# A change to a kernel

A Trainium2 kernel in raw Bass. Each change is traced through the code before it is run; then its result is given, and at the end why.

## The inputs

From the reference program:

~~~python
kernel_name = 'mk_adaln_attn_ffn_d1_seqx_r2_8c72aa'
~~~

The reference program's inputs, by name, type and shape:

~~~text
x: float32 [2, 2048, 512]
cond_1024: float32 [2, 512]
L0_cond_conv_b: float32 [512]
L0_cond_Wp: float32 [512, 128]
L0_cond_bp: float32 [128]
L0_cond_Ws: float32 [512, 64]
L0_cond_bs: float32 [64]
L0_cond_A_log: float32 [64]
L0_cond_dt_log: float32 [64]
L0_cond_Wo: float32 [64, 512]
L0_cond_bo: float32 [512]
L0_attn_ln_g: float32 [512]
L0_attn_ln_b: float32 [512]
L0_attn_W_in: float32 [512, 2048]
L0_attn_conv_w: float32 [1024, 1, 4]
L0_attn_conv_b: float32 [1024]
L0_attn_W_b: float32 [1024, 16]
L0_attn_W_c: float32 [1024, 16]
L0_attn_W_delta: float32 [1024, 1024]
L0_attn_b_delta: float32 [1024]
L0_attn_log_A: float32 [1024, 16]
L0_attn_Dp: float32 [1024]
L0_attn_W_out: float32 [1024, 512]
L0_cond2_base_layer: float32 [512, 512]
L0_cond2_w1: float32 [512, 512]
L0_cond2_b1: float32 [512]
L0_cond2_w2: float32 [512, 8192]
L0_cond2_b2: float32 [8192]
L0_cond2_ln_g: float32 [512]
L0_cond2_ln_b: float32 [512]
L0_ffn_w1: float32 [2048, 512]
L0_ffn_b1: float32 [2048]
L0_ffn_w2: float32 [512, 2048]
L0_ffn_b2: float32 [512]
~~~

## The kernel

This version passes the check below. Parts that the changes do not touch are left out, as marked.

~~~python
from contextlib import ExitStack
import concourse.bass as bass
from concourse import mybir
ALU = mybir.AluOpType
ACT = mybir.ActivationFunctionType
F32 = mybir.dt.float32
BF16 = mybir.dt.bfloat16
AX = mybir.AxisListType
P = 128
B, L, D = 2, 2048, 512
T = 256
NBLK = B * L // T
NT = T // P
KD = D // P
# ... lines 15 to 22 left out
F = 2048
KF = F // P
RANK = 8
EPS = 1e-5
MAGIC = 12582912.0
CAP = 2.0 ** 40
V_TAP, V_CONVB, V_BP, V_BS, V_ALOG, V_DTLOG = 0, 8, 12, 13, 14, 15
V_LNG, V_LNB, V_CW, V_CB, V_BD, V_DP, V_LOGA = 16, 20, 24, 56, 64, 72, 80
# ... lines 31 to 41 left out
    bank = BANK[job]
    if isinstance(k, int):
        return sum(len(jobs_of(i, bank)) for i in range(-1, k)) + jobs_of(k, bank).index(job)
# ... lines 45 to 47 left out
def wait(eng, sem, value):
    if isinstance(value, int) and value <= 0:
        return
    eng.wait_ge(sem, value)
def scan_phase(nc, V, big, s_big, vec, xT_in, w_p, w_s, w_o, w_in, w_bc, w_delta, w_out, f_w1, f_w2, c2_w1, c2_w2,
               lr_dram, x2_dram):
    ctx = ExitStack()
    with ctx:
        def sb(name, shape, dt=F32):
            return ctx.enter_context(nc.sbuf_tensor(name, shape, dt))
# ... lines 58 to 64 left out
        Wo = sb("Wo", [N0 + 1, D])
# ... lines 66 to 68 left out
        Wout = sb("Wout", [P, ND, D])
        nA = sb("nA", [P, ND, NS])
        ident = sb("ident", [P, P])
# ... lines 72 to 89 left out
        xn = xbr_buf[:, 0:NT * D].rearrange("p (a d) -> p a d", a=NT)
# ... lines 91 to 101 left out
        x2row = sb("x2row", [P, D])
# ... lines 103 to 110 left out
        xw = xbr_buf[0:2, 0:2 * D].rearrange("p (s c) -> p s c", s=2)
# ... lines 112 to 175 left out
        def run_steps(eng, step):
            step(-1, 1, True, False, False)
            step(0, 0, True, False, True)
            with eng.Fori(0, (NBLK - 2) // 2) as i:
                step(2 * i + 1, 1, True, True, True)
                step(2 * i + 2, 0, True, True, True)
            step(NBLK - 1, 1, False, True, True)
            step(NBLK, 0, False, True, False)
        def delta_ready(eng, k, dt):
            eng.wait_ge(s_delta, 4 * k + dt // 2 + 1)
# ... lines 186 to 189 left out
        def _(sp):
# ... lines 191 to 199 left out
            def step(k, par, front, back, scan):
# ... lines 201 to 255 left out
            step(-1, 1, True, False, False)
            step(0, 0, True, False, True)
            with sp.Fori(0, (NBLK - 4) // 2) as i:
                step(2 * i + 1, 1, True, True, True)
                step(2 * i + 2, 0, True, True, True)
            step(NBLK - 3, 1, True, True, True)
            step(NBLK - 2, 0, True, True, True)
            step(NBLK - 1, 1, False, True, True)
            step(NBLK, 0, False, True, False)
# ... lines 265 to 267 left out
        def _(pool):
            nc.gpsimd.memset(ident[:, :], 1.0).then_inc(s_zero, 1)
# ... lines 270 to 277 left out
            nc.gpsimd.affine_select(out=ident[:, :], in_=ident[:, :], compare_op=ALU.is_equal, fill=0.0,
# ... lines 279 to 283 left out
            def step(k, par, front, back, scan):
                for q in range(NQ):
                    dt, g = q // NG, q % NG
                    if front and q == 8:
                        rstd(k + 1)
                    if isinstance(k, int) and k == NBLK - 1:
                        if q == 0:
                            pool.wait_ge(full[BANK["PRJ"]], jobs_before("PRJ", k - 1) + 1)
                            nc.gpsimd.memset(ones, 1.0).then_inc(s_ones, 1)
                        if q == 5:
                            pool.wait_ge(s_cln, 4)
                            for b in range(2):
                                r = nc.gpsimd.tensor_tensor(cs[:, 1, b:b + 1], cs[:, 1, b:b + 1], half[:, 0:1],
                                                            ALU.pow)
                            r.then_inc(s_cpow, 1)
                    if not scan:
                        continue
                    if g == 0:
                        wait(pool, s_xb, 2 * k + (2 if dt >= ND // 2 else 1))
                        wait(pool, s_tr, NQ * k + NG * (dt - 2) + 1)
                        nc.gpsimd.tensor_tensor(xdp[:, dt % 2, :], xb[:, par, dt, :],
                                                V[:, V_DP + dt:V_DP + dt + 1].to_broadcast([P, T]), ALU.mult)\
                            .then_inc(s_xdp, 1)
                    pool.wait_ge(s_scan, NQ * k + q + 1)
                    h = ring[:, q % RING, :, :]
                    nc.gpsimd.tensor_tensor(carry[:, par, dt, G * g:G * g + G].rearrange("p (g o) -> p g o", o=1),
                                            h[:, :, T - 1:T], ident1, ALU.mult).then_inc(s_carry, 1)
                    if dt == 0:
                        pool.wait_ge(s_cl[g], 16 * k + 16)
                    pool.wait_ge(s_carry, NQ * k + q + 1)
                    nc.gpsimd.tensor_tensor(h, h, Cbc[:, G * g:G * g + G, :], ALU.mult).then_inc(s_hc, 1)
            run_steps(pool, step)
        @block.scalar
        def _(act):
# ... lines 318 to 320 left out
            nc.scalar.activation(sc0[0:N0, 0:2], sc0[0:N0, 0:2], ACT.Ln, bias=1.0).then_inc(s_setA, 1)
            nc.scalar.activation(nA[:, :, :].rearrange("p a b -> p (a b)"), V[:, V_LOGA:V_LOGA + ND * NS], ACT.Exp)\
                .then_inc(s_setA, 1)
            def step(k, par, front, back, scan):
# ... lines 325 to 328 left out
                def prj():
# ... lines 330 to 332 left out
                    nc.scalar.activation(e0[:, :], ps[0:N0, 0:T], ACT.Exp, bias=sc0[0:N0, 4:5]).then_inc(s_e0, 1)
                    wait(act, s_c0, 6 * n)
                    nc.scalar.activation(c0[:, :], ps[N0:P, 0:T], ACT.Tanh, bias=sc0[N0:P, 4:5]).then_inc(s_tanh, 1)
                def prj_ln():
                    act.wait_ge(s_c0, 6 * n + 1)
                    nc.scalar.activation(e0[:, :], e0[:, :], ACT.Ln, bias=1.0).then_inc(s_l0, 1)
                def wout(tt):
# ... lines 340 to 345 left out
                    nc.scalar.activation(x2row[:, :], ps[:, :], ACT.Copy).then_inc(free[BANK[job]], 1)
                def x1copy(tt):
                    ps = take(f"WO{tt}")
                    wait(act, s_delta, 4 * n)
                    nc.scalar.activation(xn[:, tt, :], ps[:, :], ACT.Copy).then_inc(free[BANK[f"WO{tt}"]], 1)
                def norm():
                    act.wait_ge(s_nrm, 2 * n + 2)
                    for tt in range(NT):
                        r = nc.scalar.activation(xn[:, tt, :], xn[:, tt, :], ACT.Identity, bias=nrm[:, 2, tt:tt + 1],
                                                 scale=nrm[:, 1, tt:tt + 1])
                    r.then_inc(s_xn, 1)
                def turn(j):
                    ps = take(f"XNT{j}")
                    for i in range(2):
                        d = 2 * j + i
                        r = nc.scalar.activation(xnT[:, d, :], ps[:, T * i:T * i + T], ACT.Identity,
                                                 bias=V[:, V_LNB + d:V_LNB + d + 1],
                                                 scale=V[:, V_LNG + d:V_LNG + d + 1])
                    r.then_inc(free[BANK[f"XNT{j}"]], 1)
                def zcopy(j):
                    ps = take(f"Z{j}")
                    if j == 0:
                        wait(act, s_gate, ND * k)
                    nc.scalar.activation(zs[:, fp, j // 2, 512 * (j % 2):512 * (j % 2) + 512], ps[:, :], ACT.Copy)\
                        .then_inc(free[BANK[f"Z{j}"]], 1)
                def xcopy(j):
# ... lines 372 to 374 left out
                    nc.scalar.activation(xbr[:, j % 2, :, 3:T + 3], ps[:, :].rearrange("p (m t) -> p m t", m=2),
                                         ACT.Copy).then_inc(s_xbr, 1)
                    for m in range(2):
                        mt = 2 * j + m
                        r = nc.scalar.activation(xb[:, fp, mt, :], ps[:, T * m:T * m + T], ACT.Identity,
                                                 bias=V[:, V_CB + mt:V_CB + mt + 1],
                                                 scale=V[:, V_CW + 4 * mt + 3:V_CW + 4 * mt + 4])
# ... lines 382 to 394 left out
                def bc():
                    ps = take("BC")
                    wait(act, s_bcw, 16 * n)
                    nc.scalar.activation(bcs[:, :], ps[0:2 * NS, 0:T], ACT.Copy).then_inc(free[BANK["BC"]], 1)
                def dexp(j, late):
# ... lines 400 to 403 left out
                    for m in range(2):
                        mt = 2 * j + m
                        bias = V[:, V_BD + mt:V_BD + mt + 1]
                        nc.scalar.activation(lnbuf[:, j % 2, T * m:T * m + T], ps[:, T * m:T * m + T], ACT.Exp,
                                             bias=bias).then_inc(s_dexp, 1)
                        r = nc.scalar.activation(delta[:, par if late else fp, mt, :], ps[:, T * m:T * m + T],
                                                 ACT.Identity, bias=bias)
                    r.then_inc(free[BANK[f"DL{j}"]], 1)
                def dln(j, late):
                    act.wait_ge(s_dmin, 4 * (k if late else n) + j + 1)
                    nc.scalar.activation(lnbuf[:, j % 2, :], lnbuf[:, j % 2, :], ACT.Ln, bias=1.0).then_inc(s_dln, 1)
                def gT(pair, gp):
                    ps = take(f"GT{pair}")
                    nc.scalar.activation(xb[:, gp, 2 * pair:2 * pair + 2, :],
                                         ps[:, :].rearrange("p (m t) -> p m t", m=2), ACT.Copy)\
                        .then_inc(free[BANK[f"GT{pair}"]], 1)
                def gelu():
                    act.wait_ge(s_h, 1)
                    for m in range(KD):
                        r = nc.scalar.activation(hT[:, m, :], work[0][:, 8 + 2 * m:8 + 2 * m + 2], ACT.Gelu,
                                                 bias=V[:, V_C2B1 + m:V_C2B1 + m + 1])
                    r.then_inc(s_hT, 1)
                def rowcopy(c):
# ... lines 427 to 431 left out
                    nc.scalar.activation(xw[:, c % 2, :], work[0][0:2, :], ACT.Copy).then_inc(s_rowcp, 1)
# ... lines 433 to 442 left out
                for q in range(NQ + 1):
# ... lines 444 to 468 left out
                    wait(act, s_scan, NQ * k + q - 1)
                    for i in range(G):
                        s = G * g + i
                        r = nc.scalar.activation(a_ps[q % 2][:, i, :], delta[:, par, dt, :], ACT.Exp,
                                                 scale=nA[:, dt, s:s + 1])
                    r.then_inc(s_a, 1)
            run_steps(act, step)
        @block.vector
        def _(dve):
# ... lines 478 to 483 left out
            dve.scalar_tensor_tensor(sc0[0:N0, 2:3], sc0[0:N0, 0:1], -1.0, sc0[0:N0, 1:2], ALU.mult, ALU.mult)\
                .then_inc(s_setD, 1)
            dve.wait_ge(s_setD, 3)
            dve.tensor_scalar(sc0[0:N0, 3:4], sc0[0:N0, 2:3], 1.0, None, ALU.add).then_inc(s_setD, 1)
            dve.wait_ge(s_ident, 1)
            dve.tensor_scalar(nA[:, :, :], nA[:, :, :], -1.0, None, ALU.mult).then_inc(s_setD, 1)
            dve.wait_ge(s_w[0], 16)
            for tap in range(2):
                for d in range(KD):
                    r = dve.tensor_scalar(Wtap[:, tap, d, :], Wp[:, d, :],
                                          V[:, V_TAP + 4 * tap + d:V_TAP + 4 * tap + d + 1], None, ALU.mult)
                r.then_inc(s_setD, 1)
            dve.wait_ge(s_biasmm, 1)
            dve.tensor_tensor(sc0[:, 4:5], work[0][:, 0:1], V[:, V_BP:V_BP + 1], ALU.add).then_inc(s_setD, 1)
            def step(k, par, front, back, scan):
# ... lines 499 to 502 left out
                def scan0():
# ... lines 504 to 506 left out
                    dve.scalar_tensor_tensor(e0[:, :], ps[0:N0, 0:T], sc0[0:N0, 4:5], e0[:, :],
                                             ALU.add, ALU.max).then_inc(s_c0, 1)
                    dve.wait_ge(s_c0, base + 2)
                    dve.scalar_tensor_tensor(st0[:, :], ps[0:N0, T:2 * T], V[0:N0, V_BS:V_BS + 1], e0[:, :],
                                             ALU.add, ALU.mult).then_inc(free[BANK["PRJ"]], 1)
                    dve.wait_ge(free[BANK["PRJ"]], jobs_before("PRJ", k) + 1)
                    dve.tensor_tensor_scan(st0[:, :], sc0[0:N0, 3:4].to_broadcast([N0, T]), st0[:, :], carry0[:, fp:fp + 1],
                                           ALU.mult, ALU.add).then_inc(s_c0, 1)
# ... lines 515 to 517 left out
                    dve.scalar_tensor_tensor(y0[0:N0, :], st0[:, :], sc0[0:N0, 1:2], c0[:, :],
                                             ALU.mult, ALU.mult).then_inc(s_c0, 1)
# ... lines 520 to 524 left out
                def stats():
# ... lines 526 to 534 left out
                    dve.tensor_scalar(nrm[:, 0, :], mv[:, :, 1], EPS, None, ALU.add).then_inc(s_stat, 1)
                def stats2():
                    dve.wait_ge(s_rstd, n + 1)
                    dve.scalar_tensor_tensor(nrm[:, 2, :], mv[:, :, 0], -1.0, nrm[:, 1, :], ALU.mult, ALU.mult)\
# ... lines 539 to 546 left out
                def conv(j):
# ... lines 548 to 552 left out
                    for c, tap in enumerate((2, 1, 0)):
                        for m in range(2):
# ... lines 555 to 557 left out
                            dve.scalar_tensor_tensor(xb[:, fp, mt, :], xbr[:, sl, m, tap:tap + T],
                                                     V[:, V_CW + 4 * mt + tap:V_CW + 4 * mt + tap + 1],
                                                     xb[:, fp, mt, :], ALU.mult, ALU.add).then_inc(s_conv, 1)
# ... lines 561 to 568 left out
                def gate(dt, kk, gp):
# ... lines 570 to 574 left out
                    dve.tensor_tensor(gbuf[:, dt % 2, :, :], yT_ps[:, :, :], zs[:, gp, :, P * dt:P * dt + P],
                                      ALU.mult).then_inc(s_gate, 1)
                def cond_norm(part):
                    def over_d(v):
                        return v.rearrange("p (a b) -> p a b", a=1).to_broadcast([P, KD, 2])
                    if part == 0:
                        dve.wait_ge(s_csum, 1)
                        dve.tensor_scalar(cs[:, 0, :], work[0][:, 0:2], 1.0 / D, None, ALU.mult).then_inc(s_cln, 1)
                        dve.wait_ge(s_cln, 1)
                        dve.tensor_tensor(ct[:, 0, :, :], cond, over_d(cs[:, 0, :]), ALU.subtract).then_inc(s_cln, 1)
                        dve.wait_ge(s_cln, 2)
                        dve.tensor_tensor(ct[:, 1, :, :], ct[:, 0, :, :], ct[:, 0, :, :], ALU.mult)\
                            .then_inc(s_cln, 1)
                    elif part == 1:
                        dve.wait_ge(s_csum, 2)
                        dve.tensor_scalar(cs[:, 1, :], work[0][:, 2:4], 1.0 / D, EPS, ALU.mult, ALU.add)\
                            .then_inc(s_cln, 1)
                    else:
                        dve.wait_ge(s_cpow, 1)
                        dve.tensor_tensor(ct[:, 1, :, :], ct[:, 0, :, :], over_d(cs[:, 1, :]), ALU.mult)\
                            .then_inc(s_cln, 1)
                        dve.wait_ge(s_cln, 5)
                        for d in range(KD):
                            dve.tensor_scalar(ct[:, 2, d, :], ct[:, 1, d, :], V[:, V_L2G + d:V_L2G + d + 1],
                                              V[:, V_L2B + d:V_L2B + d + 1], ALU.mult, ALU.add).then_inc(s_cln, 1)
                def bx(q):
                    dt, g = q // NG, q % NG
                    if g == 0:
                        delta_ready(dve, k, dt)
                        dve.wait_ge(s_xb, 2 * k + (2 if dt >= ND // 2 else 1))
                        wait(dve, s_bx, NQ * k + q)
                        dve.tensor_tensor(u_ps, delta[:, par, dt, :], xb[:, par, dt, :], ALU.mult).then_inc(s_u, 1)
                        dve.wait_ge(s_u, ND * k + dt + 1)
                    wait(dve, s_tr, NQ * k + q + 1 - RING)
                    if dt == 0:
                        dve.wait_ge(s_bl[g], 16 * k + 16)
                    dve.tensor_tensor(ring[:, q % RING, :, :],
                                      u_ps.rearrange("p (a t) -> p a t", a=1).to_broadcast([P, G, T]),
                                      Bbc[:, G * g:G * g + G, :], ALU.mult).then_inc(s_bx, 1)
                def scans(q):
# ... lines 615 to 617 left out
                    for i in range(G):
                        s = G * g + i
                        r = dve.tensor_tensor_scan(ring[:, q % RING, i, :], a_ps[q % 2][:, i, :],
                                                   ring[:, q % RING, i, :], carry[:, par, dt, s:s + 1],
                                                   ALU.mult, ALU.add)
# ... lines 623 to 648 left out
            run_steps(dve, step)
        @block.tensor
        def _(pe):
# ... lines 652 to 659 left out
            def step(k, par, front, back, scan):
# ... lines 661 to 664 left out
                def give(job):
                    wait(pe, free[BANK[job]], jobs_before(job, k))
# ... lines 667 to 690 left out
                def turn():
                    pe.wait_ge(s_xn, n + 1)
                    for j in range(2):
                        ps = give(f"XNT{j}")
                        for i in range(2):
                            for tt in range(NT):
                                d = 2 * j + i
                                r = pe.transpose(ps[:, T * i + P * tt:T * i + P * tt + P],
                                                 xn[:, tt, P * d:P * d + P], ident[:, :])
# ... lines 700 to 752 left out
                def turn_states(q, kk):
                    dt, g = q // NG, q % NG
                    if g == 0:
                        wait(pe, s_gate, ND * kk + dt)
                        pe.wait_ge(s_xdp, ND * kk + dt + 1)
                        for tt in range(NT):
                            pe.matmul(yT_ps[:, tt, :], xdp[:, dt % 2, P * tt:P * tt + P], ident[:, :],
                                      is_transpose=True, start=(tt == 0), stop=False, skip_group_check=True)
                    pe.wait_ge(s_hc, NQ * kk + q + 1)
                    for i in range(G):
                        for tt in range(NT):
                            r = pe.matmul(yT_ps[:, tt, :], ring[:, q % RING, i, P * tt:P * tt + P],
                                          ident[:, :], is_transpose=True, start=False,
                                          stop=(g == NG - 1 and i == G - 1), skip_group_check=True)
                    r.then_inc(s_tr, 1)
                def turn_gated(pair, kk):
                    ps = give(f"GT{pair}")
                    pe.wait_ge(s_gate, ND * kk + 2 * pair + 2)
                    for m in range(2):
                        for tt in range(NT):
                            r = pe.transpose(ps[:, T * m + P * tt:T * m + P * tt + P], gbuf[:, m, tt, :], ident[:, :])
# ... lines 774 to 840 left out
            run_steps(pe, step)
def ffn_phase(nc, V, big, s_big, x_in, x2_dram, lr_dram, c2_b2, base, b1, b2, out):
    ctx = ExitStack()
    with ctx:
        def sb(name, shape, dt=F32):
            return ctx.enter_context(nc.sbuf_tensor(name, shape, dt))
# ... lines 847 to 850 left out
        lay = sb("lay", [P, 2, KD, D])
        q1 = sb("q1", [P, KD, F], BF16)
        q2 = sb("q2", [P, KF, D], BF16)
        b1r = sb("b1r", [P, F])
        b2r = sb("b2r", [P, D])
        ident = sb("fident", [P, P])
# ... lines 857 to 861 left out
        with setup:
            def tb(name, shape, dt=F32):
                return setup.enter_context(nc.sbuf_tensor(name, shape, dt))
            basew = tb("basew", [P, KD, D])
            lr = tb("lr", [RANK, 2, 2, D])
            lrb = tb("lrb", [RANK, 2, D])
# ... lines 868 to 874 left out
            PART = KD * F // NPART
            @block.sync
            def _(sp):
# ... lines 878 to 881 left out
                sp.dma_start(b1r[:, :], b1.partition_broadcast(P)).then_inc(s["rows"], 16)
                sp.dma_start(b2r[:, :], b2.partition_broadcast(P)).then_inc(s["rows"], 16)
                sp.wait_ge(s["rows"], 32)
            @block.gpsimd
            def _(pool):
                nc.gpsimd.memset(ident[:, :], 1.0).then_inc(z["const"], 1)
                nc.gpsimd.memset(ones[:, :], 1.0).then_inc(z["const"], 1)
                nc.gpsimd.memset(pows[:, 0:1], -0.5).then_inc(z["const"], 1)
                nc.gpsimd.memset(pows[:, 1:2], -1.0).then_inc(z["const"], 1)
                pool.wait_ge(z["const"], 4)
                nc.gpsimd.affine_select(out=ident[:, :], in_=ident[:, :], compare_op=ALU.is_equal, fill=0.0,
                                        base=0, pattern=[[-1, P]], channel_multiplier=1).then_inc(z["sel"], 1)
                pool.wait_ge(z["sel"], 1)
                nc.gpsimd.tensor_copy(identb[:, :], ident[:, :]).then_inc(z["sel"], 1)
            @block.scalar
            def _(act):
                for i, q in enumerate((q1, q2)):
                    act.wait_ge(s_big[i], 16)
                    nc.scalar.activation(q[:, :, :].rearrange("p a b -> p (a b)"), big[i][:, :], ACT.Abs,
                                         accum_out=mq[:, i:i + 1]).then_inc(z["abs"], 1)
                for i in range(2):
                    act.wait_ge(z["q"], 3 * i + 3)
                    for c in range(NPART):
                        v = big[i][:, PART * c:PART * c + PART]
                        nc.scalar.activation(v, v, ACT.Copy, scale=mq[:, 4 + i:5 + i], bias=MAGIC)\
                            .then_inc(z["scaled"], 1)
            @block.tensor
            def _(pe):
                pe.wait_ge(z["lrb"], 2)
                for b in range(2):
                    for d in range(KD):
                        i = KD * b + d
                        if i >= 2:
                            pe.wait_ge(z["laye"], i - 1)
                        pe.matmul(psA[i % 2][:, :], lr[:, b, 0, P * d:P * d + P], lr[:, b, 1, :],
                                  start=True, stop=True).then_inc(z["lay"], 1)
                pe.wait_ge(z["const"], 4)
                for i in range(2):
                    pe.wait_ge(z["abs"], i + 1)
                    if i:
                        pe.wait_ge(z["q"], 1)
                    pe.matmul(psW[:, i:i + 1], ones[:, :], mq[:, i:i + 1], start=True, stop=True)\
                        .then_inc(z["sum"], 1)
            @block.vector
            def _(dve):
                def scales(i):
                    dve.wait_ge(z["sum"], i + 1)
                    dve.tensor_scalar(mq[:, 2 + i:3 + i], psW[:, i:i + 1], 1.0 / (D * F), EPS, ALU.mult, ALU.max)\
                        .then_inc(z["q"], 1)
                    dve.wait_ge(z["q"], 3 * i + 1)
                    dve.reciprocal(mq[:, 4 + i:5 + i], mq[:, 2 + i:3 + i]).then_inc(z["q"], 1)
                    dve.tensor_scalar(mq[:, 6 + i:7 + i], mq[:, 2 + i:3 + i], 1.0 / 127.0, None, ALU.mult)\
                        .then_inc(z["q"], 1)
                def cut(i, c):
                    n = NPART * i + c
                    v = big[i][:, PART * c:PART * c + PART]
                    dst = (q1, q2)[i][:, :, :].rearrange("p a b -> p (a b)")[:, PART * c:PART * c + PART]
                    dve.wait_ge(z["scaled"], n + 1)
                    dve.tensor_scalar(v, v, MAGIC, 1.0, ALU.subtract, ALU.min).then_inc(z["cut"], 1)
                    dve.wait_ge(z["cut"], n + 1)
                    r = dve.tensor_scalar(dst, v, -1.0, None, ALU.max)
                    if n == 2 * NPART - 1:
                        r.then_inc(z["done"], 1)
                dve.wait_ge(s["lr"], 48)
                for b in range(2):
                    dve.tensor_tensor(lr[:, b, :, :], lr[:, b, :, :], lrb[:, :, :], ALU.add).then_inc(z["lrb"], 1)
                dve.wait_ge(s["base"], 16)
                dve.wait_ge(z["sel"], 2)
                for d in range(KD):
                    r = dve.tensor_tensor(basew[:, d, P * d:P * d + P], basew[:, d, P * d:P * d + P], ident[:, :],
                                          ALU.add)
                r.then_inc(z["eye"], 1)
                dve.wait_ge(z["eye"], 1)
                for b in range(2):
                    for d in range(KD):
                        i = KD * b + d
                        dve.wait_ge(z["lay"], i + 1)
                        dve.tensor_tensor(lay[:, b, d, :], psA[i % 2][:, :], basew[:, d, :], ALU.add)\
                            .then_inc(z["laye"], 1)
                for i in range(2):
                    scales(i)
                for i in range(2):
                    for c in range(NPART):
                        cut(i, c)
# ... lines 966 to 973 stand in the diff
        qa = sb("qa", [P, D], BF16)
        qaT = sb("qaT", [P, KD, P], BF16)
        hb = sb("hb", [P, 2, F])
        ht = sb("ht", [P, F])
        qh = sb("qh", [P, F], BF16)
        qhT = sb("qhT", [P, KF, P], BF16)
        orow = sb("orow", [P, 2, D])
        m1 = sb("m1", [P, 2, 10])
        m2 = sb("m2", [P, 2, 10])
        x3_ps = pb("x3_ps", [P, D])
        h_ps = pb("h_ps", [P, F])
        o_ps = pb("o_ps", [P, D])
        t_full = pb("t_ps", [P, KD * P])
        t_ps = t_full[:, :].rearrange("p (d t) -> p d t", d=KD)
        t2_ps = t_full[:, :].bitcast(BF16).rearrange("p (d t) -> p d t", d=8)
        th_ps = pb("th_ps", [P, 8, P], BF16)
        s_lp = [sem(f"s_lp{i}") for i in range(2)]
        s_lx = [sem(f"s_lx{i}") for i in range(2)]
        s_os = [sem(f"s_os{i}") for i in range(2)]
        g = {x: sem(f"g_{x}") for x in
             ["x2", "x2b", "x2t", "x2T", "x3", "sq", "mx", "p1", "rt", "qa", "qat", "qaT", "h", "hb", "gl",
# ... lines 995 to 1006 stand in the diff
        def rows_of(t, j):
            return t[bass.ds(j, 1)].rearrange("a p d -> (a p) d")
        def dcount(j, p):
            return 8 * (j - p) + 16 if not isinstance(j, int) else 16 * (j // 2) + 16
        @block.sync
        def _(sp):
            def load(j, p):
                wait(sp, g["x2"], j - 1)
                sp.dma_start(xp[:, p, :], rows_of(x2_dram.rearrange("n t p d -> (n t) p d"), j))\
# ... lines 1016 to 1023 stand in the diff
            for j in range(3):
                load(j, j % 2)
            run_steps(sp, step)
            for p in range(2):
# ... lines 1028 to 1067 stand in the diff
                wait(pe, g["rt"], j)
                for d in range(KD):
                    r = pe.matmul(x3_ps[:, :], x2T[:, d, :], lay[:, batch, d, :], start=(d == 0), stop=(d == KD - 1))
                r.then_inc(g["x3"], 1)
            def turn_qa(j):
                pe.wait_ge(g["qa"], j + 1)
                wait(pe, g["qhT"], 2 * (j - 1))
                for d in range(KD):
                    r = pe.transpose(th_ps[:, d, :], qa[:, P * d:P * d + P], identb[:, :])
                r.then_inc(g["qat"], 1)
            def product_h(j):
                pe.wait_ge(g["qaT"], j + 1)
                wait(pe, g["hb"], j)
                for c in range(F // 512):
                    for d in range(KD):
                        r = pe.matmul(h_ps[:, 512 * c:512 * c + 512], qaT[:, d, :], q1[:, d, 512 * c:512 * c + 512],
                                      start=(d == 0), stop=(d == KD - 1))
                r.then_inc(g["h"], 1)
            def turn_qh(j):
                pe.wait_ge(g["qh"], j + 1)
                if is_tile(j + 1):
                    pe.wait_ge(g["qaT"], j + 2)
                if is_tile(j + 3):
                    pe.wait_ge(g["x2T"], j + 4)
                for half, ps in enumerate((th_ps, t2_ps)):
                    for d in range(8):
# ... lines 1094 to 1116 stand in the diff
        def _(act):
            def turn_x2(j):
                act.wait_ge(g["x2t"], j + 1)
# ... lines 1120 to 1152 stand in the diff
        def _(dve):
            def mean_square(m, width, ssum, done, j):
                dve.wait_ge(g[ssum], j + 1)
                dve.tensor_scalar(m[:, 2:3], m[:, 0:1], 1.0 / width, EPS, ALU.mult, ALU.add).then_inc(g[done], 1)
            def factors(m, smax, done, j, wi):
                base = 5 * j
                dve.wait_ge(g[done + "r"], j + 1)
                dve.wait_ge(g[smax], j + 1)
                dve.tensor_scalar(m[:, 4:5], m[:, 1:2], m[:, 3:4], 1e-5, ALU.mult, ALU.max).then_inc(g[done], 1)
                dve.wait_ge(g[done], base + 2)
                dve.reciprocal(m[:, 5:6], m[:, 4:5]).then_inc(g[done], 1)
                dve.tensor_scalar(m[:, 7:8], m[:, 4:5], mq[:, 6 + wi:7 + wi], None, ALU.mult).then_inc(g[done], 1)
# ... lines 1165 to 1213 stand in the diff
    lr_dram = nc.dram_tensor("lr_rows", (2 * RANK, 2, D), F32, kind="Internal").ap()
    with ExitStack() as ctx:
        V = ctx.enter_context(nc.sbuf_tensor("V", [P, NV], F32))
        big = [ctx.enter_context(nc.sbuf_tensor(f"big{i}", [P, KD * F], F32)) for i in range(2)]
        s_big = [ctx.enter_context(nc.semaphore(f"s_big{i}")) for i in range(2)]
        scan_phase(nc, V, big, s_big, a["vec"], a["xT"], a["w_p"], a["w_s"], a["w_o"], a["w_in"], a["w_bc"],
                   a["w_delta"], a["w_out"], a["f_w1"], a["f_w2"], a["c2_w1"], a["c2_w2"], lr_dram, x2_dram)
        ffn_phase(nc, V, big, s_big, a["x"], x2_dram, lr_dram, a["c2_b2"], a["base"], a["f_b1"], a["f_b2"],
                  a["out"])
def kernel(**inputs):
    import numpy as np
    import concourse.bacc as bacc
    from concourse.bass_utils import run_bass_kernel_spmd
    i = {k: np.asarray(v) for k, v in inputs.items()}
    def tiles(w):
        return np.ascontiguousarray(w.reshape(w.shape[0] // P, P, -1).transpose(1, 0, 2))
    def cols(v):
        v = v.reshape(-1)
        if v.size < P:
            return np.concatenate([v, np.zeros(P - v.size, v.dtype)]).reshape(P, 1)
        return v.reshape(-1, P).T
    cond = i["cond_1024"]
    vec = np.concatenate([
        cols(cond), cols(i["L0_cond_conv_b"]), cols(i["L0_cond_bp"]), cols(i["L0_cond_bs"]),
        cols(i["L0_cond_A_log"]), cols(i["L0_cond_dt_log"]), cols(i["L0_attn_ln_g"]), cols(i["L0_attn_ln_b"]),
        i["L0_attn_conv_w"].reshape(ND, P, 4).transpose(1, 0, 2).reshape(P, 4 * ND),
        cols(i["L0_attn_conv_b"]), cols(i["L0_attn_b_delta"]), cols(i["L0_attn_Dp"]),
        i["L0_attn_log_A"].reshape(ND, P, NS).transpose(1, 0, 2).reshape(P, ND * NS),
        cond.reshape(2, KD, P).transpose(2, 1, 0).reshape(P, 2 * KD),
        cols(i["L0_cond2_ln_g"]), cols(i["L0_cond2_ln_b"]), cols(i["L0_cond2_b1"])], axis=1)
    x = i["x"]
    xp = np.concatenate([np.zeros((B, 1, D), x.dtype), x], axis=1).transpose(0, 2, 1).reshape(B, KD, P, L + 1)
    xT = np.stack([xp[n % 2, :, :, (n // 2) * T:(n // 2) * T + T + 1].transpose(1, 0, 2) for n in range(NBLK)])
    by_blocks = x.reshape(B, L // T, NT, P, D).transpose(1, 0, 2, 3, 4).reshape(NBLK * NT, P, D)
    w2 = i["L0_cond2_w2"].reshape(KD, P, 2, D, RANK).transpose(2, 4, 1, 0, 3).reshape(2 * RANK, P, KD, D)
    b2 = i["L0_cond2_b2"].reshape(2, D, RANK).transpose(2, 0, 1)
    arrays = {
        "vec": vec, "xT": xT, "x": by_blocks,
        "w_p": tiles(i["L0_cond_Wp"]), "w_s": tiles(i["L0_cond_Ws"]),
        "w_o": np.concatenate([i["L0_cond_Wo"], i["L0_cond_bo"][None]]),
        "w_in": tiles(i["L0_attn_W_in"]).reshape(P, KD * 2 * DI),
        "w_bc": tiles(np.concatenate([i["L0_attn_W_b"], i["L0_attn_W_c"]], axis=1)),
        "w_delta": tiles(i["L0_attn_W_delta"]).reshape(P, ND * DI), "w_out": tiles(i["L0_attn_W_out"]),
        "c2_w1": tiles(i["L0_cond2_w1"]), "c2_w2": w2, "c2_b2": b2,
        "base": tiles(i["L0_cond2_base_layer"]),
        "f_w1": tiles(i["L0_ffn_w1"].T).reshape(P, KD * F), "f_w2": tiles(i["L0_ffn_w2"].T).reshape(P, KF * D),
        "f_b1": i["L0_ffn_b1"], "f_b2": i["L0_ffn_b2"],
    }
    arrays = {k: np.ascontiguousarray(v) for k, v in arrays.items()}
    nc = bacc.Bacc("TRN2", target_bir_lowering=False, num_devices=1)
    aps = {k: nc.dram_tensor(f"in_{k}", v.shape, mybir.dt.from_np(v.dtype), kind="ExternalInput").ap()
           for k, v in arrays.items()}
    aps["out"] = nc.dram_tensor("out_rows", (NBLK * NT, P, D), F32, kind="ExternalOutput").ap()
    build(nc, aps)
    r = run_bass_kernel_spmd(nc, [{f"in_{k}": v for k, v in arrays.items()}], core_ids=[0])
    got = r.results[0]["out_rows"]
    return got.reshape(L // T, B, NT, P, D).transpose(1, 0, 2, 3, 4).reshape(B, L, D)
~~~

## The check

Each version is built for the chip and then run in the instruction-level simulator with its race detector on. The run must end, and the outputs must be finite and agree with the reference within bounds. A version can fail by a data race, a semaphore race, a deadlock, NaN or inf, wrong values, a read of memory that it has not written, or a refusal by the build. The simulator fills memory that was never written with NaN and refuses most reads of bytes that still belong to an earlier tile.

## Change 1, to the kernel above

~~~diff
--- before.py
+++ after.py
@@ -966,8 +966,8 @@
         NTILE = B * L // P
         xp = sb("xp", [P, 2, D])
         xx = sb("xx", [P, 2, D])
-        x2 = sb("x2", [P, 2, D])
-        x2b = sb("x2b", [P, 4, D])
+        x2 = sb("x2", [P, 4, D])
+        x2b = sb("x2b", [P, 2, D])
         x2T = sb("x2T", [P, KD, P])
         junk = sb("junk", [P, F])
         rt = sb("rt", [P, D])
@@ -995,12 +995,12 @@
               "sq2", "mx2", "p2", "p1r", "p2r", "ht", "qh", "qht", "qhT", "o", "or"]}
         block = ctx.enter_context(nc.Block())
         def run_steps(eng, step):
-            for j in (-2, -1, 0, 1):
+            for j in (-3, -2, -1, 0, 1, 2):
                 step(j, j % 4)
-            with eng.Fori(0, (NTILE - 8) // 4) as i:
+            with eng.Fori(0, (NTILE - 12) // 4) as i:
                 for c in range(4):
-                    step(4 * i + (c + 2), (c + 2) % 4)
-            for j in range(NTILE - 6, NTILE):
+                    step(4 * i + (c + 3), (c + 3) % 4)
+            for j in range(NTILE - 9, NTILE):
                 step(j, j % 4)
         def is_tile(j):
             return not isinstance(j, int) or 0 <= j < NTILE
@@ -1016,8 +1016,8 @@
                     .then_inc(s_lp[p], 16)
                 sp.dma_start(xx[:, p, :], rows_of(x_in, j)).then_inc(s_lx[p], 16)
             def step(j, c):
-                if is_tile(j + 5):
-                    load(j + 5, (c + 1) % 2)
+                if is_tile(j + 6):
+                    load(j + 6, c % 2)
                 if is_tile(j):
                     sp.wait_ge(g["or"], j + 1)
                     sp.dma_start(rows_of(out, j), orow[:, c % 2, :]).then_inc(s_os[c % 2], 16)
@@ -1028,40 +1028,39 @@
                 sp.wait_ge(s_os[p], 16 * NTILE // 2)
         @block.gpsimd
         def _(pool):
-            def add(j, p):
+            def add(j, c):
+                p = c % 2
                 pool.wait_ge(s_lp[p], dcount(j, p))
                 pool.wait_ge(s_lx[p], dcount(j, p))
-                wait(pool, g["x2t"], j - 1)
-                wait(pool, g["x2b"], j - 1)
-                nc.gpsimd.tensor_tensor(x2[:, p, :], xp[:, p, :], xx[:, p, :], ALU.add).then_inc(g["x2"], 1)
+                wait(pool, g["x2t"], j - 3)
+                wait(pool, g["x2b"], j - 3)
+                nc.gpsimd.tensor_tensor(x2[:, c, :], xp[:, p, :], xx[:, p, :], ALU.add).then_inc(g["x2"], 1)
             def add_b2(j, c):
                 pool.wait_ge(g["x2"], j + 1)
-                wait(pool, g["or"], j - 3)
-                nc.gpsimd.tensor_tensor(x2b[:, c, :], x2[:, c % 2, :], b2r[:, :], ALU.add).then_inc(g["x2b"], 1)
+                wait(pool, g["or"], j - 1)
+                nc.gpsimd.tensor_tensor(x2b[:, c % 2, :], x2[:, c, :], b2r[:, :], ALU.add).then_inc(g["x2b"], 1)
             def root(m, done, j):
                 pool.wait_ge(g[done], 5 * j + 1)
                 nc.gpsimd.tensor_tensor(m[:, 3:4], m[:, 2:3], pows[:, 0:1], ALU.pow).then_inc(g[done + "r"], 1)
             def step(j, c):
-                if is_tile(j + 2):
-                    root(m1[:, c % 2, :], "p1", j + 2)
-                if is_tile(j + 4):
-                    add(j + 4, c % 2)
+                if is_tile(j + 3):
+                    root(m1[:, (c + 1) % 2, :], "p1", j + 3)
                 if is_tile(j + 1):
                     root(m2[:, (c + 1) % 2, :], "p2", j + 1)
-                if is_tile(j + 4):
-                    add_b2(j + 4, c)
+                    add_b2(j + 1, (c + 1) % 4)
+                if is_tile(j + 5):
+                    add(j + 5, (c + 1) % 4)
             for j in range(2):
                 add(j, j)
-                add_b2(j, j)
             run_steps(pool, step)
         @block.tensor
         def _(pe):
-            def turn_x2(j, p):
+            def turn_x2(j, c):
                 pe.wait_ge(g["x2"], j + 1)
                 wait(pe, g["qhT"], 2 * (j - 3))
                 wait(pe, g["x2T"], j)
                 for d in range(KD):
-                    r = pe.transpose(t_ps[:, d, :], x2[:, p, P * d:P * d + P], ident[:, :])
+                    r = pe.transpose(t_ps[:, d, :], x2[:, c, P * d:P * d + P], ident[:, :])
                 r.then_inc(g["x2t"], 1)
             def product_x3(j, batch):
                 pe.wait_ge(g["x2T"], j + 1)
@@ -1094,23 +1093,24 @@
                         r = pe.transpose(ps[:, d, :], qh[:, P * (8 * half + d):P * (8 * half + d) + P], identb[:, :])
                     r.then_inc(g["qht"], 1)
             def product_o(j):
-                pe.wait_ge(g["qhT"], 2 * j + 2)
                 wait(pe, g["or"], j)
                 for d in range(KF):
+                    if d % 8 == 0:
+                        pe.wait_ge(g["qhT"], 2 * j + d // 8 + 1)
                     r = pe.matmul(o_ps[:, :], qhT[:, d, :], q2[:, d, :], start=(d == 0), stop=(d == KF - 1))
                 r.then_inc(g["o"], 1)
             def step(j, c):
-                if is_tile(j + 2):
-                    product_x3(j + 2, (c + 2) % 4 // 2)
-                if is_tile(j + 1):
-                    turn_qa(j + 1)
-                if is_tile(j + 3):
-                    turn_x2(j + 3, (c + 1) % 2)
                 if is_tile(j + 1):
                     product_h(j + 1)
+                if is_tile(j + 3):
+                    product_x3(j + 3, (c + 3) % 4 // 2)
                 if is_tile(j):
                     turn_qh(j)
                     product_o(j)
+                if is_tile(j + 2):
+                    turn_qa(j + 2)
+                if is_tile(j + 4):
+                    turn_x2(j + 4, c)
             turn_x2(0, 0)
             run_steps(pe, step)
         @block.scalar
@@ -1120,33 +1120,34 @@
                 wait(act, g["x3"], j)
                 nc.scalar.activation(x2T[:, :, :], t_ps[:, :, :], ACT.Copy).then_inc(g["x2T"], 1)
             def step(j, c):
-                p = c % 2
-                if is_tile(j):
-                    act.wait_ge(g["p2"], 5 * j + 5)
-                    wait(act, g["qh"], j)
-                    nc.scalar.activation(ht[:, :], hb[:, p, :], ACT.Copy, scale=m2[:, p, 6:7], bias=MAGIC)\
-                        .then_inc(g["ht"], 1)
-                if is_tile(j + 2):
-                    act.wait_ge(g["x3"], j + 3)
-                    wait(act, g["p1"], 5 * (j + 1))
+                p = (c + 1) % 2
+                if is_tile(j + 1):
+                    act.wait_ge(g["hb"], j + 2)
+                    nc.scalar.activation(hb[:, p, :], hb[:, p, :], ACT.Gelu).then_inc(g["gl"], 1)
+                if is_tile(j + 3):
+                    act.wait_ge(g["x3"], j + 4)
+                    wait(act, g["p1"], 5 * (j + 2))
                     wait(act, g["sq2"], j + 1)
                     nc.scalar.activation(junk[:, 0:D], x3_ps[:, :], ACT.Square, accum_out=m1[:, p, 0:1])\
                         .then_inc(g["sq"], 1)
+                if is_tile(j + 1):
+                    act.wait_ge(g["gl"], j + 2)
+                    if is_tile(j + 3):
+                        act.wait_ge(g["sq"], j + 4)
+                    nc.scalar.activation(junk[:, :], hb[:, p, :], ACT.Square, accum_out=m2[:, p, 0:1])\
+                        .then_inc(g["sq2"], 1)
                 if is_tile(j + 3):
-                    turn_x2(j + 3)
-                if is_tile(j + 2):
-                    act.wait_ge(g["p1"], 5 * (j + 2) + 5)
-                    wait(act, g["qa"], j + 2)
+                    act.wait_ge(g["p1"], 5 * (j + 3) + 5)
+                    wait(act, g["qa"], j + 3)
                     nc.scalar.activation(rt[:, :], x3_ps[:, :], ACT.Copy, scale=m1[:, p, 6:7], bias=MAGIC)\
                         .then_inc(g["rt"], 1)
+                if is_tile(j + 4):
+                    turn_x2(j + 4)
                 if is_tile(j + 1):
-                    act.wait_ge(g["hb"], j + 2)
-                    nc.scalar.activation(hb[:, 1 - p, :], hb[:, 1 - p, :], ACT.Gelu).then_inc(g["gl"], 1)
-                    act.wait_ge(g["gl"], j + 2)
-                    if is_tile(j + 2):
-                        act.wait_ge(g["sq"], j + 3)
-                    nc.scalar.activation(junk[:, :], hb[:, 1 - p, :], ACT.Square, accum_out=m2[:, 1 - p, 0:1])\
-                        .then_inc(g["sq2"], 1)
+                    act.wait_ge(g["p2"], 5 * (j + 1) + 5)
+                    wait(act, g["qh"], j + 1)
+                    nc.scalar.activation(ht[:, :], hb[:, p, :], ACT.Copy, scale=m2[:, p, 6:7], bias=MAGIC)\
+                        .then_inc(g["ht"], 1)
             turn_x2(0)
             run_steps(act, step)
         @block.vector
@@ -1165,49 +1166,51 @@
                 dve.wait_ge(g[done], base + 4)
                 dve.tensor_scalar(m[:, 6:7], m[:, 5:6], 127.0, m[:, 3:4], ALU.mult, ALU.mult).then_inc(g[done], 1)
             def step(j, c):
-                p = c % 2
+                p = (c + 1) % 2
                 if is_tile(j):
                     dve.wait_ge(g["ht"], j + 1)
                     wait(dve, g["qht"], 2 * j)
                     dve.tensor_scalar(qh[:, :], ht[:, :], MAGIC, 127.0, ALU.subtract, ALU.min).then_inc(g["qh"], 1)
-                if is_tile(j + 2):
-                    dve.wait_ge(g["sq"], j + 3)
-                    dve.tensor_reduce(m1[:, p, 1:2], x3_ps[:, :], AX.X, ALU.max, apply_absolute_value=True)\
-                        .then_inc(g["mx"], 1)
-                    mean_square(m1[:, p, :], D, "sq", "p1", j + 2)
+                if is_tile(j + 1):
+                    dve.wait_ge(g["h"], j + 2)
+                    wait(dve, g["ht"], j)
+                    dve.scalar_tensor_tensor(hb[:, p, :], h_ps[:, :], m1[:, p, 7:8], b1r[:, :],
+                                             ALU.mult, ALU.add).then_inc(g["hb"], 1)
                 if is_tile(j):
                     for half, ps in enumerate((th_ps, t2_ps)):
                         dve.wait_ge(g["qht"], 2 * j + half + 1)
                         wait(dve, g["o"], j)
                         dve.tensor_copy(qhT[:, 8 * half:8 * half + 8, :], ps[:, :, :]).then_inc(g["qhT"], 1)
-                if is_tile(j + 2):
-                    factors(m1[:, p, :], "mx", "p1", j + 2, 0)
-                if is_tile(j + 1):
-                    dve.wait_ge(g["h"], j + 2)
-                    wait(dve, g["ht"], j)
-                    dve.scalar_tensor_tensor(hb[:, 1 - p, :], h_ps[:, :], m1[:, 1 - p, 7:8], b1r[:, :],
-                                             ALU.mult, ALU.add).then_inc(g["hb"], 1)
-                if is_tile(j + 2):
-                    dve.wait_ge(g["rt"], j + 3)
-                    wait(dve, g["qat"], j + 2)
-                    dve.tensor_scalar(qa[:, :], rt[:, :], MAGIC, 127.0, ALU.subtract, ALU.min).then_inc(g["qa"], 1)
+                if is_tile(j + 3):
+                    dve.wait_ge(g["x3"], j + 4)
+                    dve.tensor_reduce(m1[:, p, 1:2], x3_ps[:, :], AX.X, ALU.max, apply_absolute_value=True)\
+                        .then_inc(g["mx"], 1)
                 if is_tile(j + 1):
                     dve.wait_ge(g["gl"], j + 2)
-                    dve.tensor_reduce(m2[:, 1 - p, 1:2], hb[:, 1 - p, :], AX.X, ALU.max, apply_absolute_value=True)\
+                    dve.tensor_reduce(m2[:, p, 1:2], hb[:, p, :], AX.X, ALU.max, apply_absolute_value=True)\
                         .then_inc(g["mx2"], 1)
-                    mean_square(m2[:, 1 - p, :], F, "sq2", "p2", j + 1)
+                if is_tile(j + 3):
+                    mean_square(m1[:, p, :], D, "sq", "p1", j + 3)
+                if is_tile(j + 1):
+                    mean_square(m2[:, p, :], F, "sq2", "p2", j + 1)
                 if is_tile(j + 2):
                     dve.wait_ge(g["qat"], j + 3)
                     wait(dve, g["h"], j + 2)
                     dve.tensor_copy(qaT[:, :, :], th_ps[:, 0:KD, :]).then_inc(g["qaT"], 1)
+                if is_tile(j + 3):
+                    factors(m1[:, p, :], "mx", "p1", j + 3, 0)
                 if is_tile(j + 1):
-                    factors(m2[:, 1 - p, :], "mx2", "p2", j + 1, 1)
+                    factors(m2[:, p, :], "mx2", "p2", j + 1, 1)
                 if is_tile(j):
                     dve.wait_ge(g["o"], j + 1)
                     dve.wait_ge(g["x2b"], j + 1)
-                    wait(dve, s_os[p], dcount(j, p) - 16)
-                    dve.scalar_tensor_tensor(orow[:, p, :], o_ps[:, :], m2[:, p, 7:8], x2b[:, c, :],
+                    wait(dve, s_os[c % 2], dcount(j, c % 2) - 16)
+                    dve.scalar_tensor_tensor(orow[:, c % 2, :], o_ps[:, :], m2[:, c % 2, 7:8], x2b[:, c % 2, :],
                                              ALU.mult, ALU.add).then_inc(g["or"], 1)
+                if is_tile(j + 3):
+                    dve.wait_ge(g["rt"], j + 4)
+                    wait(dve, g["qat"], j + 3)
+                    dve.tensor_scalar(qa[:, :], rt[:, :], MAGIC, 127.0, ALU.subtract, ALU.min).then_inc(g["qa"], 1)
             run_steps(dve, step)
 def build(nc, a):
     x2_dram = nc.dram_tensor("x2_rows", (NBLK, NT, P, D), F32, kind="Internal").ap()
~~~

### Trace

1. Hunks in the diff's order.
   - `x2` becomes four slots and `x2b` two.
   - `run_steps`: prefix -3..2, loop, tail from `NTILE - 9`.
   - SP: `load(j + 6, c % 2)`.
   - Pool: `add` takes slot `c` with waits at `j - 3`; `add_b2` moves to tile j+1 and waits `or`; `root` for m1 moves to j+3.
   - PE: `turn_x2` takes slot `c`; `product_o` waits on `qhT` per half; the step order is new (h j+1, x3 j+3, qh and o j, qa j+2, x2 j+4).
   - ACT: Gelu, Square of x3, Square of hb, rt, turn_x2, ht, with shifted tiles.
   - DVE: same work reordered. The maximum over `x3_ps` now waits `g["x3"]` instead of `g["sq"]`.

2. Space: `x2` gains two slots of D and `x2b` loses two, so the sum is unchanged. PSUM tiles are untouched: x3 one bank, h four, o one, t one, th one.

3. Trip counts: NTILE = 4096/128 = 32. The prefix gives -3..2. The loop has (32-12)//4 = 5 trips giving 3..22. The tail gives 23..31. No tile is skipped. Inside the loop `is_tile` is always true; the largest index used is 22+6 = 28, so it stays in range. The loop argument (c+3)%4 equals j%4.

4. SP: do loads overwrite xp early? The prologue loads 0, 1, 2; j=-3 loads 3 into c%2 = 1; j=25 loads 31. `wait(sp, g["x2"], j - 1)` in `load(j)` asks for add(j-2), the last reader of that slot. For load 3 this is x2 >= 2. `dcount` at j=10, p=0 is 96, six loads, which matches tiles 0,2,..,10. Closed.

5. Pool: is x2 slot j%4 free? The old tile is j-4. `wait(pool, g["x2t"], j - 3)` and the same on `x2b` count tiles 0..j-4. At j=-1: root m1 tile 2, root m2 tile 0, add_b2(0,0), then add(4,0) needing x2t>=1 and x2b>=1; add_b2(0) stands ahead on the queue. For x2b, tile j reuses the slot of j-2, and `wait(pool, g["or"], j - 1)` covers it. DVE reads `x2b[:, c % 2, :]` after x2b >= j+1, so the slot index agrees.

6. PE and its shared banks.
   - `turn_qh(j)` waits qaT >= j+2, covering turn_qa(j+1) of the step before, and x2T >= j+4, covering turn_x2(j+3).
   - turn_qa(j+2) waits qhT >= 2(j+1), so both halves of tile j have left th_ps and t2_ps. turn_x2(j+4) waits the same value.
   - At start, turn_qa(1) at j=-1 has no qhT wait, but product_h(0) ahead of it waited qaT >= 1.
   - product_o at j=0 waits qhT >= 1 for d=0..7 and >= 2 for d=8..15, matching the two copies. DVE's next overwrite waits `o`.
   - Batch (c+3)%4//2 at j=-3 is 0 for tile 0; at j=-1 (c=3) it is 6%4//2 = 1 for tile 2. Correct.

7. Small buffers.
   - m1 slot p=(c+1)%2 serves both j+1 and j+3. `hb` reads m1 column 7 of tile j+1 before `factors` of j+3 overwrites it later in the same DVE step.
   - m1 column 6 of tile j+1 was read by ACT's rt; DVE's qa(j+1) waited rt.
   - hb slot reuse waits ht >= j, meaning tiles up to j-1.
   - m2 column 7 of tile j lies in slot c%2, untouched by factors(j+1).
   - junk: Square of x3 waits sq2 >= j+1, Square of hb waits sq >= j+4. At j=29 the latter is absent, but ht(29) waited p2, which follows sq2(29).
   - rt waits qa >= j+3; qa waits qat >= j+3. All close.

8. Deadlock? At j=-3 PE does X3(0) after ACT's turn_x2(0); DVE max(0), mean, Pool root, factors; ACT rt(0), turn_x2(1); DVE qa(0). In a middle trip, j=10, PE h(11) needs qaT(11) and hb(10) from DVE step 9. DVE qh(10) needs ht(10) from ACT step 9. DVE hb(11) feeds Gelu(11). TQH(10) needs x2T(13), the next-to-last ACT item of step 9. TQA(12) needs qa(12), the last DVE item of step 9. ACT ht(11) needs p2 of tile 11 and qh(10), both available. Pool's or >= 10 is met in DVE step 9. At j=31 only qh, qhT, o and orow remain. No cycle.

9. Who else touches x3_ps while DVE takes its maximum? The removed line was `dve.wait_ge(g["sq"], j + 3)` ahead of the reduce; the new one is `dve.wait_ge(g["x3"], j + 4)`. ACT's Square reads `x3_ps[:, :]` after `act.wait_ge(g["x3"], j + 4)`. Both are released by the same increment of the last x3 matmul, and both read all 128 partitions of the same single bank.
   At j=-3, ACT has no Gelu and DVE has no earlier work in its step: both wait only x3 >= 1 and start together on tile 0. ACT's other waits there (p1 5·(-1), sq2 -2) are skipped.
   Does anything order them? `sq` is awaited only in `mean_square`, issued after the reduce. `mx` is awaited only in `factors` on DVE. ACT's rt is ordered behind through p1, but Square is not. Nothing separates the two accesses.

10. Is read against read harmless? The Trainium skill's PSUM page says not: ScalarE and VectorE reading one bank and quadrant at once raise a collision, and the reads can return wrong data. The hb pair (Square beside the maximum after `gl`) is in SBUF, where the skill gives ACT and DVE separate ports, so that pair is harmless. The old code drew the same distinction: the x3 maximum waited sq though `mean_square` waits sq itself, while the hb maximum waited only gl.

11. Other PSUM pairs: h_ps, o_ps, th_ps, t_ps each have one reading engine, with PE held off by hb, or, qaT/qhT, x2T. No second conflict.

12. Weighing: slots, counts and queue order all hold, and the values would be finite and right if both reads were harmless. The one fault is the unordered pair of reads on the x3_ps bank by ScalarE and VectorE, present from the first step and in every tile. The forecast is a PSUM bank conflict, with a remaining doubt about whether the detector counts two reads.

Verdict before the run: it fails with a data race (chance of passing: 33 in 100).

### Result

The version failed with a data race.

~~~text
PsumBankConflict: PSUM bank conflict (core 0): Activation READ(x3_ps) and the earlier DVE READ(x3_ps) both use PSUM bank 0, partitions 0-31, and nothing orders them: the earlier instruction is DVE instruction #3740 and engine Activation is only synchronized with DVE instructions through #3739.
Prior Instruction I-9585 : DVE TensorReduce wait:S[g_x3]>=1 out=[dt.float32@m1_set+1:[[20, 128], [1, 1]]] in=[dt.float32@x3_ps_set:[[512, 128], [1, 512]]] op=AluOpType.max axis=AxisListType.X apply_absolute_value=True  update:S[g_mx]++1
Current Instruction I-9258 : ACT Activation wait:S[g_x3]>=1 out=[dt.float32@junk_set:[[2048, 128], [1, 512]], dt.float32@m1_set:[[20, 128], [1, 1]]] in=[dt.float32@x3_ps_set:[[512, 128], [1, 512]], 0, 1, 0] func=ActivationFunctionType.Square  update:S[g_sq]++1
~~~

## Trying a fix

Step 9 found it. The message's pair is ACT's Square, which waits `S[g_x3]>=1`, and DVE's TensorReduce (#3740), which waits the same. ACT is synchronized with DVE only through #3739, so nothing orders their reads of `x3_ps`, bank 0. The maximum must wait for `sq` again.

~~~diff
--- before.py
+++ after.py
@@ -1183,5 +1183,5 @@
                         dve.tensor_copy(qhT[:, 8 * half:8 * half + 8, :], ps[:, :, :]).then_inc(g["qhT"], 1)
                 if is_tile(j + 3):
-                    dve.wait_ge(g["x3"], j + 4)
+                    dve.wait_ge(g["sq"], j + 4)
                     dve.tensor_reduce(m1[:, p, 1:2], x3_ps[:, :], AX.X, ALU.max, apply_absolute_value=True)\
                         .then_inc(g["mx"], 1)
~~~

The maximum over tile j+3 now starts after its Square has finished; rt stays behind it through `p1`. The risk is a cycle: Square needs x3(j+3), factors of j+2 and Gelu(j+1), whose hb(j+1) DVE writes before the maximum, so none appears. The `t_ps` and `t2_ps` readers on their shared bank are kept apart by `qhT` and `x2T`. A fault hidden behind the first remains possible, but passing is likely. Chance of passing: 90 in 100.

The patched version passed the check.

The run confirms that waiting on `sq` ends the conflict between the two `x3_ps` readers and uncovers no second fault; the patched version was not run on a chip. The patch cures the fault: the maximum now starts only after Square is done. It gives up any overlap of the two reads, and no other part of the change. The opposite order could come from an `mx` wait before ACT's Square, which was not run. The message reports that nothing orders the two reads; it does not show that they overlapped in time.

## Why change 1 failed

The deciding rule is in the message and in the Trainium skill's PSUM page: accesses by two engines to one bank and quadrant conflict when nothing keeps them apart, reads against reads included. Before the change, `dve.wait_ge(g["sq"], j + 3)` before the reduce, for tile j+2, let Square finish first.

A chip would be at risk too: that page measured overlapping ScalarE and VectorE reads raising `PSUM_COLLISION` and mostly returning wrong data. This kernel was not run on one.

The trace in hindsight. Step 9 decided it, with step 10 supplying the read-against-read rule.

Step 9 is false in "`sq` is awaited only in `mean_square`": ACT also awaits it, `act.wait_ge(g["sq"], j + 4)` before the Square of `hb`. That wait is on the engine that raises `sq` and orders no DVE read, so the conclusion stands.

Step 11 is false in "each have one reading engine" for the `t_ps` bank: `t_full` is read by ACT as `t_ps` and by DVE as `t2_ps`. The `x2T` wait in `turn_qh` and the `qhT` wait in `turn_x2` order them.

The result settles step 12's doubt: the detector counts two reads. The patched version's pass bears out that slots, counts and queue order hold once the two reads are ordered.

To carry over. When a change swaps a wait on another engine's completion for a wait on the shared producer, check whether both engines can then access one PSUM bank at once; accesses by two engines to one bank and quadrant must be ordered, even when neither writes.
